# A change to a kernel

A Trainium2 kernel in raw Bass. Each change is traced through the code before it is run; then its result is given, and at the end why.

## The inputs

The reference program's inputs, by name, type and shape:

~~~text
L0_attn_x: float32 [8, 1024, 256]
L0_attn_W_attn: float32 [768, 256]
L0_attn_b_attn: float32 [768]
L0_attn_W_proj: float32 [256, 256]
L0_attn_b_proj: float32 [256]
L0_attn_rel_emb: float32 [32, 16]
L0_ffn_in_proj_w: float32 [768, 256]
L0_ffn_in_proj_b: float32 [768]
L0_ffn_out_proj_w: float32 [256, 256]
L0_ffn_out_proj_b: float32 [256]
L0_ffn_ln1_g: float32 [256]
L0_ffn_ln1_b: float32 [256]
L0_ffn_ln2_g: float32 [256]
L0_ffn_ln2_b: float32 [256]
L0_ffn_wg: float32 [256, 8]
L0_ffn_w1: float32 [8, 256, 1024]
L0_ffn_b1: float32 [8, 1024]
L0_ffn_w2: float32 [8, 1024, 256]
L0_ffn_b2: float32 [8, 256]
~~~

## The kernel

This version passes the check below. Parts that the changes do not touch are left out, as marked.

~~~python
from contextlib import ExitStack
import numpy as np
import concourse.bass as bass
from concourse import mybir
F32 = mybir.dt.float32
BF16 = mybir.dt.bfloat16
I32 = mybir.dt.int32
U32 = mybir.dt.uint32
ALU = mybir.AluOpType
ACT = mybir.ActivationFunctionType
AX = mybir.AxisListType
P = 128
B, T, C = 8, 1024, 256
S = B * T
KB = C // P
TILES = S // P
GT = 4
GW = GT * P
# ... lines 19 to 22 left out
NE = 8
FF = 1024
CAP = S // NE
AH = 16
AD = C // AH
HG = 4
NHG = AH // HG
# ... lines 30 to 33 left out
    half = NBUCKET // 2
# ... lines 35 to 39 left out
class Core:
    def __init__(self, nc, ctx):
        self.nc, self.ctx = nc, ctx
        self.ps = ctx.enter_context(nc.psum_tensor("banks", [P, 8, 512], F32))
        self.indirect = [ctx.enter_context(nc.semaphore(f"indirect{i}")) for i in range(8)]
    def keep(self, name, shape, dt=F32):
        return self.ctx.enter_context(self.nc.sbuf_tensor(name, shape, dt))
class Phase(ExitStack):
    def __init__(self, core, name):
        super().__init__()
        self.core, self.name, self.sems = core, name, []
    def sb(self, name, shape, dt=F32):
        return self.enter_context(self.core.nc.sbuf_tensor(f"{self.name}_{name}", shape, dt))
    def sem(self, name):
        sem = self.enter_context(self.core.nc.semaphore(f"{self.name}_{name}"))
        self.sems.append(sem)
        return sem
    def block(self):
        self.callback(self._clear)
        return self.enter_context(self.core.nc.Block())
    def _clear(self):
        for sem in self.sems:
            self.core.nc.gpsimd.sem_clear(sem)
        self.core.nc.all_engine_barrier()
def wait_apart(eng, sem, value):
    eng.wait_ge(sem, value)
    if not isinstance(value, int):
        eng.nop(nofuse=True)
def row_bcast(ap_1d, n):
    return bass.AP(tensor=ap_1d.tensor, offset=ap_1d.offset, ap=[[0, P], [1, n]])
def groups(eng, count, lo, hi, body):
    for g in range(lo):
        body(g, g % 2)
    with eng.Fori(lo // 2, (count - hi) // 2) as it:
        for u in range(2):
            body(it * 2 + u, u)
    for g in range(count - hi, count):
        body(g, g % 2)
def under(g, k):
# ... lines 79 to 86 stand in the diff
    core.before = core.keep("before", [P, P])
    core.ones = core.keep("ones", [P, P])
    core.winT = core.keep("winT", [P, KB, 3 * C])
    core.woutT = core.keep("woutT", [P, KB, C])
    core.wattnT = core.keep("wattnT", [P, KB, 3 * C])
    core.wprojT = core.keep("wprojT", [P, KB, C])
    core.wg = core.keep("wg", [P, KB, NE])
    core.rows = {k: core.keep("row_" + k, [P, C]) for k in
                 ("ffn_v", "ffn_out", "ln1_g", "ln1_b", "ln2_g", "ln2_b", "attn_v", "proj")}
    core.ffn_qk_b = core.keep("ffn_qk_b", [P, 4])
    core.attn_qk_b = core.keep("attn_qk_b", [P, 4])
    core.mhalf = core.keep("mhalf", [P, GT])
    starts = bucket_starts()
    order = [(b, s) for b, s in enumerate(starts) if s is not None]
# ... lines 101 to 107 stand in the diff
        line = ph.sb("line", [AH, 2, 3 * P])
        zero = ph.sb("zero", [AH, P])
        col = ph.sb("col", [P, P], I32)
        coli = ph.sb("coli", [P, P], I32)
        colf = ph.sb("colf", [P, P])
        s_w, s_emb, s_rows, s_line, s_near, s_neard, s_flip = (
            ph.sem(x) for x in ("w", "emb", "rows", "line", "near", "neard", "flip"))
        s_pool, s_dve, s_ident, s_tps, s_tsb, s_linesb = (
            ph.sem(x) for x in ("pool", "dve", "ident", "tps", "tsb", "linesb"))
        jobs = []
        for m in range(6):
            jobs.append((m, core.winT, m * P))
        for m in range(2):
            jobs.append((6 + m, core.woutT, m * P))
        for m in range(6):
            jobs.append((8 + m, core.wattnT, m * P))
        for m in range(2):
            jobs.append((14 + m, core.wprojT, m * P))
        block = ph.block()
        @block.sync
        def _(sp):
# ... lines 129 to 144 stand in the diff
            for way in range(2):
# ... lines 146 to 151 stand in the diff
            for at, w in ((0, 2 * P), (2 * P, P)):
                sp.dma_start(neardT[:, :, at:at + w].rearrange("h p k -> p h k"), toeplitz[:, AH:2 * AH, 0:w]
# ... lines 154 to 159 stand in the diff
            nc.gpsimd.memset(core.ones[:, :], 1.0).then_inc(s_pool, 1)
            pool.wait_ge(s_pool, 2)
            nc.gpsimd.affine_select(out=core.ident[:, :], in_=core.ident[:, :], compare_op=ALU.not_equal, fill=1.0,
                                    base=0, pattern=[[-1, P]], channel_multiplier=1).then_inc(s_ident, 1)
            nc.gpsimd.affine_select(out=core.before[:, :], in_=core.ones[:, :], compare_op=ALU.is_gt, fill=0.0,
                                    base=0, pattern=[[1, P]], channel_multiplier=-1).then_inc(s_pool, 1)
            nc.gpsimd.iota(col[:, :], pattern=[[1, P]], base=P, channel_multiplier=-1).then_inc(s_ident, 1)
            nc.gpsimd.memset(flip[:, :], 0.0).then_inc(s_pool, 1)
            pool.wait_ge(s_pool, 4)
            nc.gpsimd.affine_select(out=flip[:, :], in_=flip[:, :], compare_op=ALU.not_equal, fill=1.0,
                                    base=1 - P, pattern=[[1, P]], channel_multiplier=1).then_inc(s_flip, 1)
            nc.gpsimd.memset(core.mhalf[:, :], -0.5).then_inc(s_pool, 1)
        @block.vector
        def _(dve):
            n = [0]
            def link(ins):
# ... lines 176 to 181 stand in the diff
            for j, (b, lo) in enumerate(order):
                hi = order[j + 1][1] if j + 1 < len(order) else 2 * P
                w, at = hi - lo, 2 * P - hi
                while w:
                    step = min(w, P)
                    nc.vector.tensor_scalar(line[:, 0, at:at + step], zero[:, 0:step], rel[:, b:b + 1], None, ALU.add)
                    at, w = at + step, w - step
                w, at = hi - lo + (hi == 2 * P), P - 1 + lo
                while w:
                    step = min(w, P)
                    nc.vector.tensor_scalar(line[:, 1, at:at + step], zero[:, 0:step], rel[:, b:b + 1], None, ALU.add)
                    at, w = at + step, w - step
            nc.vector.memset(line[:, 1, 0:P - 1], BIG).then_inc(s_linesb, 1)
            nc.vector.memset(line[:, 0, 2 * P:3 * P], BIG).then_inc(s_linesb, 1)
            dve.wait_ge(s_ident, 2)
            link(nc.vector.tensor_copy(core.identb[:, :], core.ident[:, :]))
            link(nc.vector.tensor_scalar(coli[:, :], col[:, :], 15, None, ALU.bitwise_and))
            link(nc.vector.tensor_copy(colf[:, :], coli[:, :]))
            for h in range(FH):
                link(nc.vector.tensor_scalar(core.mask[:, h * P:(h + 1) * P], colf[:, :], 1.0, -BIG, ALU.min, ALU.mult))
# ... lines 202 to 216 stand in the diff
            pe.wait_ge(s_w, 64)
            for i, (slot, _, _) in enumerate(jobs):
                if i >= 4:
                    pe.wait_ge(s_tsb, i - 3)
                for k in range(KB):
# ... lines 222 to 227 stand in the diff
                pe.wait_ge(s_tsb, i - 3)
# ... lines 229 to 327 stand in the diff
    y1g = y1d.rearrange("(p t) c -> p (t c)", p=P)
    with Phase(core, name) as ph:
        xin = ph.sb("xin", [P, 2, GT, C])
        xres = ph.sb("xres", [P, 2, GT, C])
        xT = ph.sb("xT", [P, 2, KB, GW])
        qT = ph.sb("qT", [P, 2, 2, GW])
# ... lines 334 to 346 left out
        s_load = [ph.sem("load0"), ph.sem("load1")]
        s_store = [ph.sem("store0"), ph.sem("store1")]
        (s_xst, s_xmv, s_xve, s_xrs, s_xn, s_xres, s_xTps, s_xTsb, s_qkps, s_qsb, s_ksb, s_vps, s_vsb,
         s_sps, s_negm, s_exp, s_rinv, s_pn, s_pTps, s_pTsb, s_ops, s_osb, s_yps, s_res, s_yst, s_ymv, s_yve, s_yrs,
         s_yn, s_ymul, s_y1, s_yTps, s_yTsb, s_lgps, s_lgsb, s_kz) = (ph.sem(x) for x in (
# ... lines 352 to 354 left out
        bank = [core.ps[:, i, :] for i in range(8)]
        TR, QK, VY, SC, PT, OO = (0, 1), 2, 3, (4, 5), 6, 7
        def exist(n):
            return not under(n, 1), not isinstance(n, int) or n < NG - 1, not isinstance(n, int) or n < NG - 2
        block = ph.block()
        @block.sync
        def _(sp):
            def store(n, u):
                sp.wait_ge(s_y1, n + 1)
                sp.dma_start(y1g[:, bass.ds(n * GT * C, GT * C)], y1[:, u, :, :].rearrange(
                    "p t c -> p (t c)")).then_inc(s_store[u], 16)
            def body(n, u):
                if not under(n, 2):
                    sp.wait_ge(s_xres, n - 1)
                    sp.wait_ge(s_xTps, 2 * n - 2)
                sp.dma_start(xin[:, u, :, :].rearrange("p t c -> p (t c)"),
                             xg[:, bass.ds(n * GT * C, GT * C)]).then_inc(s_load[u], 16)
                if not under(n, 3):
                    store(n - 3, 1 - u)
            groups(sp, NG, 4, 0, body)
# ... lines 375 to 537 left out
        def _(act):
# ... lines 539 to 545 left out
            def xT_out(n, u):
                for k in range(KB):
                    act.wait_ge(s_xTps, 2 * n + k + 1)
                    nc.scalar.copy(xT[:, u, k, :], bank[TR[k]]).then_inc(s_xTsb, 1)
            def yT_out(n):
                for k in range(KB):
                    act.wait_ge(s_yTps, 2 * n + k + 1)
                    nc.scalar.copy(y1T[:, k, :], bank[TR[k]]).then_inc(s_yTsb, 1)
# ... lines 554 to 590 left out
        def _(dve):
            def x_stats(n, u):
# ... lines 593 to 601 left out
                nc.vector.tensor_scalar(xve[:, :], xmv[:, :, 1], EPS, None, ALU.add).then_inc(s_xve, 1)
# ... lines 603 to 608 left out
            def y_stats(n):
# ... lines 610 to 618 left out
                nc.vector.tensor_scalar(yve[:, :], ymv[:, :, 1], EPS, None, ALU.add).then_inc(s_yve, 1)
# ... lines 620 to 632 left out
            def normalise(n, t):
# ... lines 634 to 636 left out
                nc.vector.tensor_tensor(prob[:, t % 2, :, :], prob[:, t % 2, :, :], over(rinv[:, t % 2, :], P, 2),
                                        ALU.mult).then_inc(s_pn, 1)
# ... lines 639 to 641 left out
            def q_out(n, u, j):
                dve.wait_ge(s_qkps, 4 * n + j + 1)
                nc.vector.tensor_scalar(qT[:, u, j, :], bank[QK], core.ffn_qk_b[:, j:j + 1], FD ** -0.5,
                                        ALU.add, ALU.mult).then_inc(s_qsb, 1)
            def v_out(n, u, h):
                dve.wait_ge(s_vps, 2 * n + h + 1)
                nc.vector.tensor_tensor(vv[:, u, 2 * h:2 * h + 2, :], bank[VY].rearrange("p (t c) -> p t c", t=2),
                                        over(core.rows["ffn_v"][:, :], 2, 1), ALU.add).then_inc(s_vsb, 1)
            def y_out(n, u, h):
                dve.wait_ge(s_yps, 2 * n + h + 1)
                dve.wait_ge(s_xres, n + 1)
                nc.vector.tensor_tensor(res[:, 2 * h:2 * h + 2, :], bank[VY].rearrange("p (t c) -> p t c", t=2),
                                        xres[:, u, 2 * h:2 * h + 2, :], ALU.add).then_inc(s_res, 1)
# ... lines 655 to 707 left out
        def _(pool):
# ... lines 709 to 714 left out
            def y_scale(n, u):
                pool.wait_ge(s_yn, n + 1)
                nc.gpsimd.tensor_tensor(y1[:, u, :, :], y1[:, u, :, :], over(core.rows["ln1_g"][:, :], GT, 1),
                                        ALU.mult).then_inc(s_ymul, 1)
            def y_shift(n, u):
                pool.wait_ge(s_ymul, n + 1)
                nc.gpsimd.tensor_tensor(y1[:, u, :, :], y1[:, u, :, :], over(core.rows["ln1_b"][:, :], GT, 1),
                                        ALU.add).then_inc(s_y1, 1)
            def x_bias(n, u):
# ... lines 724 to 726 left out
                nc.gpsimd.tensor_tensor(xres[:, u, :, :], xin[:, u, :, :], over(core.rows["ffn_out"][:, :], GT, 1),
                                        ALU.add).then_inc(s_xres, 1)
# ... lines 729 to 731 left out
            def body(n, u):
                prev, nxt, nxt2 = exist(n)
                if prev:
                    y_rstd(n - 1)
                    y_scale(n - 1, 1 - u)
                    y_shift(n - 1, 1 - u)
                if nxt2:
                    x_rstd(n + 2)
                if nxt:
                    x_bias(n + 1, 1 - u)
# ... lines 742 to 745 left out
def route(core, name, logits, slot, gate):
    nc = core.nc
    with Phase(core, name) as ph:
# ... lines 749 to 760 left out
        s_dve, s_iota, s_dif, s_ex, s_rt, s_base, s_drt, s_dbase = (ph.sem(x) for x in (
            "dve", "iota", "dif", "ex", "rt", "base", "drt", "dbase"))
        bank = [core.ps[:, i, :] for i in range(8)]
        block = ph.block()
        @block.gpsimd
        def _(pool):
            nc.gpsimd.iota(ei[:, :], pattern=[[1, NE]], base=0, channel_multiplier=0).then_inc(s_iota, 1)
        @block.scalar
        def _(act):
            act.wait_ge(s_dif, 1)
            nc.scalar.activation(ex[:, :, :], dif[:, :, :], ACT.Exp).then_inc(s_ex, 1)
        @block.tensor
        def _(pe):
            pe.wait_ge(s_rt, 1)
            nc.tensor.matmul(bank[0][:, 0:NE], core.before[:, :], rowtot[:, 0:NE], start=True, stop=True)
            nc.tensor.matmul(bank[1][:, 0:NE], core.ones[:, :], rowtot[:, 0:NE], start=True, stop=True).then_inc(s_base, 1)
            pe.wait_ge(s_drt, 1)
            nc.tensor.matmul(bank[2][:, 0:1], core.before[:, :], rowtot[:, NE:NE + 1], start=True, stop=True).then_inc(s_dbase, 1)
# ... lines 779 to 838 left out
def dispatch(core, name, y1d, disp, slot, base):
# ... lines 840 to 842 left out
    with Phase(core, name) as ph:
        ring = ph.sb("ring", [P, RING, GT, C])
        s_load = [ph.sem(f"load{i}") for i in range(RING)]
        s_sent = core.indirect[0:RING]
        block = ph.block()
        @block.sync
        def _(sp):
            for n in range(NG):
                if n >= RING:
                    sp.wait_ge(s_sent[n % RING], base + 16 * GT * (n // RING))
                sp.dma_start(ring[:, n % RING, :, :].rearrange("p t c -> p (t c)"),
                             y1g[:, n * GT * C:(n + 1) * GT * C]).then_inc(s_load[n % RING], 16)
        @block.gpsimd
        def _(pool):
            for n in range(NG):
                pool.wait_ge(s_load[n % RING], 16 * (n // RING + 1))
                for t in range(GT):
                    i = n * GT + t
                    pool.indirect_dma_start(disp, bass.IndirectOffsetOnAxis(ap=slot[:, i:i + 1], axis=0),
                                            ring[:, n % RING, t, :], None).then_inc(s_sent[n % RING], 16)
            for r in range(RING):
                pool.wait_ge(s_sent[r], base + 16 * TILES // RING)
def experts(core, name, disp, zd, w12d, b12d):
    nc = core.nc
    with Phase(core, name) as ph:
        w12 = ph.sb("w12", [P, KB, NE * C])
        b12 = ph.sb("b12", [P, NE * C])
        s_w = ph.sem("w")
# ... lines 871 to 873 left out
        s_load = [ph.sem("load0"), ph.sem("load1")]
        s_store = [ph.sem("store0"), ph.sem("store1")]
        s_tps, s_tsb0, s_tsb1, s_zps, s_zsb = (ph.sem(x) for x in ("tps", "tsb0", "tsb1", "zps", "zsb"))
        bank = [core.ps[:, i, :] for i in range(8)]
        rows = disp.rearrange("(g p t) c -> g p (t c)", p=P, t=GT)
        outs = zd.rearrange("(g p t) c -> g p (t c)", p=P, t=GT)
        block = ph.block()
        @block.sync
        def _(sp):
            def body(n, u):
                if not under(n, 2):
                    sp.wait_ge(s_tps, 2 * (n - 1))
                if under(n, 1):
                    sp.dma_start(w12[:, :, :].rearrange("p k c -> p (k c)"), w12d).then_inc(s_w, 16)
                    sp.dma_start(b12[:, :], b12d).then_inc(s_w, 16)
                sp.dma_start(xs[:, u, :, :].rearrange("p t c -> p (t c)"), rows[bass.ds(n, 1), :, :].rearrange(
                    "o p c -> p (o c)")).then_inc(s_load[u], 16)
            groups(sp, NG, 2, 0, body)
        @block.tensor
        def _(pe):
            def transposes(n, u):
# ... lines 895 to 898 left out
                for k in range(KB):
# ... lines 900 to 902 left out
                    mm.then_inc(s_tps, 1)
# ... lines 904 to 917 left out
            pe.wait_ge(s_w, 32)
            def body(n, u):
                if not (isinstance(n, int) and n == NG - 1):
                    transposes(n + 1, 1 - u)
                products(n, u)
            groups(pe, NG, 2, 2, body)
        @block.scalar
        def _(act):
            def xT_out(n, u):
                act.wait_ge(s_tps, 2 * n + 1)
                nc.scalar.copy(xT[:, u, 0, :], bank[2 * u]).then_inc(s_tsb0, 1)
            xT_out(0, 0)
            def body(n, u):
                if not (isinstance(n, int) and n == NG - 1):
                    xT_out(n + 1, 1 - u)
                act.wait_ge(s_zsb, 2 * n + 2)
                act.dma_start(outs[bass.ds(n, 1), :, :].rearrange("o p c -> p (o c)"),
                              z[:, u, :, :].rearrange("p t c -> p (t c)")).then_inc(s_store[u], 16)
# ... lines 936 to 939 left out
        def _(dve):
            def xT_out(n, u):
                dve.wait_ge(s_tps, 2 * n + 2)
                nc.vector.tensor_copy(xT[:, u, 1, :], bank[2 * u + 1]).then_inc(s_tsb1, 1)
            xT_out(0, 0)
            dve.wait_ge(s_w, 32)
            def body(n, u):
                if not (isinstance(n, int) and n == NG - 1):
                    xT_out(n + 1, 1 - u)
                if not under(n, 2):
                    dve.wait_ge(s_store[u], (n - u) * 8)
                for h in range(2):
                    dve.wait_ge(s_zps, 2 * n + h + 1)
                    nc.vector.tensor_tensor(z[:, u, 2 * h:2 * h + 2, :],
                                            bank[4 + h].rearrange("p (t c) -> p t c", t=2),
                                            over(b12[:, bass.ds((n - u) * (C // 2), C)], 2, 1),
                                            ALU.add).then_inc(s_zsb, 1)
            groups(dve, NG, 2, 2, body)
def combine(core, name, x, y1d, zd, out, slot, gate, base):
# ... lines 959 to 961 left out
    with Phase(core, name) as ph:
# ... lines 963 to 970 left out
        s_ld = [ph.sem(f"ld{i}") for i in range(RING)]
        s_out = [ph.sem(f"out{i}") for i in range(RING)]
        s_sum, s_st, s_mv, s_ve, s_sd, s_rs, s_norm, s_inv, s_xb, s_fin = (ph.sem(n) for n in (
            "sum", "st", "mv", "ve", "sd", "rs", "norm", "inv", "xb", "fin"))
        s_scaled = ph.sem("scaled")
        block = ph.block()
        @block.gpsimd
        def _(pool):
            def x_bias(n):
                r = n % RING
                pool.wait_ge(s_ld[r], (n - r) * 8 + 32)
                nc.gpsimd.tensor_tensor(xr[:, r, :, :], xr[:, r, :, :], over(core.rows["ln2_b"][:, :], GT, 1),
                                        ALU.add).then_inc(s_xb, 1)
# ... lines 984 to 1009 left out
            def body(n, r):
                if not under(n, RING):
                    sp.wait_ge(s_fin, n - RING + 1)
                for src, dst in ((grp[1], y), (grp[0], xr)):
                    sp.dma_start(dst[:, r, :, :].rearrange("p t c -> p (t c)"),
                                 src[:, bass.ds(n * GT * C, GT * C)]).then_inc(s_ld[r], 16)
                if not under(n, 3):
                    store(n - 3, (r - 3) % RING)
# ... lines 1018 to 1028 left out
            def body(n, r):
                if not (isinstance(n, int) and n == NG - 1):
                    root(n + 1, r + 1)
                act.wait_ge(s_rs, n + 1)
                for t in range(GT):
                    ins = nc.scalar.activation(res[:, r, t, :], res[:, r, t, :], ACT.Identity,
                                               bias=nb[:, r % 2, t:t + 1], scale=rs[:, r % 2, t:t + 1])
                ins.then_inc(s_norm, 1)
# ... lines 1037 to 1078 left out
            def body(n, r):
                factors(n, r)
                if not (isinstance(n, int) and n == NG - 1):
                    sums(n + 1, r + 1)
                if not under(n, 1):
                    scale(n - 1, r - 1)
                    finish(n - 1, r - 1)
# ... lines 1086 to 1088 left out
def attention_qkv(core, x, qd, kd, vall):
    nc = core.nc
    rows = x.rearrange("(g t p) c -> g p t c", p=P, t=GT)
    with Phase(core, "qkv") as ph:
# ... lines 1093 to 1097 left out
        s_load = [ph.sem("load0"), ph.sem("load1")]
        s_store = [ph.sem(f"store{j}") for j in range(4)]
        (s_xst, s_xmv, s_xve, s_xrs, s_xn, s_tps, s_tsb0, s_tsb1, s_qkps, s_f, s_hi, s_r, s_mid, s_lo, s_vps, s_vsb) = (
            ph.sem(x) for x in ("xst", "xmv", "xve", "xrs", "xn", "tps", "tsb0", "tsb1", "qkps", "f", "hi", "r",
# ... lines 1102 to 1106 left out
        block = ph.block()
        @block.sync
        def _(sp):
            def load(n, u):
                if not under(n, 2):
                    sp.wait_ge(s_tps, 2 * (n - 1))
# ... lines 1113 to 1116 left out
            def body(n, u):
                if exist(n)[1]:
                    load(n + 2, u)
                for j in range(4):
                    sp.wait_ge(s_lo, 4 * n + j + 1)
                    dst = (qd, kd)[j // 2][bass.ds((n - u) * P + (j % 2) * P, P), :, u * GW:(u + 1) * GW]
                    sp.dma_start(dst, part[:, j, :, :]).then_inc(s_store[j], 16)
# ... lines 1124 to 1127 left out
        def _(pe):
            def transposes(n, u):
# ... lines 1130 to 1133 left out
                for k in range(KB):
# ... lines 1135 to 1137 left out
                    mm.then_inc(s_tps, 1)
# ... lines 1139 to 1162 left out
        def _(act):
            def xT_out(n, u):
                act.wait_ge(s_tps, 2 * n + 1)
                nc.scalar.copy(xT[:, u, 0, :], bank[0]).then_inc(s_tsb0, 1)
            def high(n, j):
# ... lines 1168 to 1170 left out
                nc.scalar.copy(part[:, j, 0, :], f[:, j, :]).then_inc(s_hi, 1)
            def middle(n, j):
                act.wait_ge(s_r, 4 * n + j + 1)
                nc.scalar.copy(part[:, j, 1, :], f[:, j, :]).then_inc(s_mid, 1)
            xT_out(0, 0)
            def body(n, u):
                high(n, 0)
                high(n, 1)
                middle(n, 0)
                if exist(n)[0]:
                    xT_out(n + 1, 1 - u)
                high(n, 2)
                middle(n, 1)
                high(n, 3)
                middle(n, 2)
                middle(n, 3)
            groups(act, NG, 2, 2, body)
        @block.vector
        def _(dve):
            def x_stats(n, u):
# ... lines 1191 to 1199 left out
                nc.vector.tensor_scalar(xve[:, :], xmv[:, :, 1], EPS, None, ALU.add).then_inc(s_xve, 1)
# ... lines 1201 to 1206 left out
            def value(n, j):
# ... lines 1208 to 1210 left out
                nc.vector.tensor_scalar(f[:, j, :], bank[QK[j]], core.attn_qk_b[:, j:j + 1],
                                        -(AD ** -0.5) if j < 2 else 1.0, ALU.add, ALU.mult).then_inc(s_f, 1)
# ... lines 1213 to 1215 left out
            def xT_out(n, u):
                dve.wait_ge(s_tps, 2 * n + 2)
                nc.vector.tensor_copy(xT[:, u, 1, :], bank[1]).then_inc(s_tsb1, 1)
            def v_out(n, u, h):
                dve.wait_ge(s_vps, 2 * n + h + 1)
                j = u * GT + 2 * h
                nc.vector.tensor_tensor(
# ... lines 1223 to 1225 left out
                    ALU.add).then_inc(s_vsb, 1)
# ... lines 1227 to 1256 left out
            def body(n, u):
                for j in range(4):
                    pool.wait_ge(s_mid, 4 * n + j + 1)
                    nc.gpsimd.tensor_tensor(part[:, j, 2, :], f[:, j, :], part[:, j, 1, :], ALU.subtract).then_inc(s_lo, 1)
                if exist(n)[1]:
                    x_rstd(n + 2)
# ... lines 1263 to 1275 left out
    half = QB // 2
# ... lines 1277 to 1289 left out
def attention_core(core, qd, kd, neard, neardT, lowd, vall):
# ... lines 1291 to 1312 left out
        half, _, ii = step(s)
# ... lines 1314 to 1324 left out
    with Phase(core, "attn") as ph:
# ... lines 1326 to 1337 left out
        s_load = [ph.sem(f"load{i}") for i in range(3)]
        s_bT = [ph.sem(f"bT{i}") for i in range(3)]
        s_near = [ph.sem(f"near{hh}") for hh in range(HG)]
        s_part = [ph.sem("part0"), ph.sem("part1")]
        s_lowd = [ph.sem("lowd0"), ph.sem("lowd1")]
        s_row = [ph.sem("row0"), ph.sem("row1")]
        s_fin = [ph.sem("fin0"), ph.sem("fin1")]
        (s_vz, s_one, s_vb, s_bz, s_lz, s_S, s_low, s_lowT, s_chain, s_ST, s_exp, s_PV, s_Osb, s_Y, s_rinv,
         s_marked, s_seed) = (
            ph.sem(x) for x in ("vz", "one", "vb", "bz", "lz", "S", "low", "lowT", "chain", "ST", "exp", "PV", "Osb",
# ... lines 1348 to 1358 left out
        block = ph.block()
        @block.sync
        def _(sp):
# ... lines 1362 to 1383 left out
            def rows(n, u, half):
# ... lines 1385 to 1399 left out
            def body(n, u):
                if not (isinstance(n, int) and n + 2 >= NU):
                    load(n + 2, (u + 2) % 3)
                if not last(n):
                    rows(*after(n, u), 0)
                if not (isinstance(n, int) and n + 2 >= NU):
                    near(n + 2)
                if not last(n):
                    rows(*after(n, u), 1)
            triples(sp, NU, 3, 2, body)
        @block.tensor
        def _(pe):
# ... lines 1412 to 1423 left out
            def tile(n, u, t):
# ... lines 1425 to 1433 left out
                at = 0
# ... lines 1435 to 1441 left out
            def weigh_v(n, u, g):
# ... lines 1443 to 1449 left out
                for i in range(TILES_OF[g]):
                    at = 0
# ... lines 1452 to 1491 left out
        def _(act):
            def seed(n, u, t):
                pieces = TILE[t][4]
                if t == 0:
                    act.wait_ge(s_bT[u], (n - u) * 64 // 3 + 64 if isinstance(n, int) else (n - u) // 3 * 64 + 64)
# ... lines 1497 to 1502 left out
                else:
                    nc.scalar.copy(tbank[t % 2][:, 3 * P:4 * P], bias[:, 0, 0:P])
                    nc.scalar.copy(tbank[t % 2][:, 0:3 * P], near).then_inc(s_seed, 1)
# ... lines 1506 to 1518 left out
            def copy_o(n, half):
# ... lines 1520 to 1522 left out
                nc.scalar.copy(oT[:, :], obank[half]).then_inc(s_Osb, 1)
            def body(n, u):
                for t in range(NT):
                    exps(n, u, t)
                    if t == COPY_AT[0]:
                        copy_o(n, 0)
                    if t == COPY_AT[1] and not under(n, 1):
                        copy_o(n - 1, 1)
# ... lines 1531 to 1537 left out
        def _(dve):
# ... lines 1539 to 1555 left out
            def finish(n, half):
# ... lines 1557 to 1560 left out
                nc.vector.tensor_tensor(
# ... lines 1562 to 1564 left out
                    over(rinv[:, half, :, :].rearrange("p i h -> p (i h)"), AD, 2), ALU.mult).then_inc(s_fin[half], 1)
# ... lines 1566 to 1574 left out
            def body(n, u):
                for t in range(NT):
                    if not last(n):
                        for s in STEPS_AT[t]:
                            minimum(n + 1, s)
                        for half in range(2):
                            if t == LOW_AT[half]:
                                turn_low(n + 1, half)
                    if t == FIN_AT[0]:
                        finish(n, 0)
                    if t == FIN_AT[1] and not under(n, 1):
                        finish(n - 1, 1)
# ... lines 1587 to 1589 left out
        def _(pool):
# ... lines 1591 to 1595 left out
            def parts(n, half):
# ... lines 1597 to 1600 left out
                nc.gpsimd.tensor_copy(lowp[:, half, 0, :], lowT[:, half, :]).then_inc(s_chain, 1)
                wait_apart(pool, s_chain, count + 1)
                nc.gpsimd.tensor_tensor(lowr[:, half, :], lowT[:, half, :], lowp[:, half, 0, :],
                                        ALU.subtract).then_inc(s_chain, 1)
                wait_apart(pool, s_chain, count + 2)
                nc.gpsimd.tensor_copy(lowp[:, half, 1, :], lowr[:, half, :]).then_inc(s_chain, 1)
                wait_apart(pool, s_chain, count + 3)
# ... lines 1608 to 1618 left out
            def body(n, u):
                if not last(n):
                    values(*after(n, u))
                    parts(n + 1, 0)
                    parts(n + 1, 1)
            triples(pool, NU, 3, 2, body)
def attention_out(core, x, vall, out):
    nc = core.nc
    rows, outs = (a.rearrange("(g t p) c -> g p t c", p=P, t=GT) for a in (x, out))
    with Phase(core, "proj") as ph:
# ... lines 1629 to 1631 left out
        s_load = [ph.sem("load0"), ph.sem("load1")]
        s_store = [ph.sem("store0"), ph.sem("store1")]
        s_y, s_xb, s_tps, s_tsb0, s_tsb1, s_ops, s_osb = (ph.sem(x) for x in (
            "y", "xb", "tps", "tsb0", "tsb1", "ops", "osb"))
        bank = [core.ps[:, i, :] for i in range(8)]
        block = ph.block()
        @block.sync
        def _(sp):
            def body(n, u):
                if not under(n, 2):
                    sp.wait_ge(s_store[u], (n - u) * 8)
                sp.dma_start(xr[:, u, :, :], rows[bass.ds(n, 1), :, :, :].rearrange(
                    "o p t c -> p (o t) c")).then_inc(s_load[u], 16)
            groups(sp, NG, 2, 0, body)
        @block.gpsimd
        def _(pool):
            def body(n, u):
                if not under(n, 2):
                    pool.wait_ge(s_tps, 2 * (n - 1))
                nc.gpsimd.tensor_copy(y[:, u, :, :].rearrange("p t (g d) -> p t g d", g=NHG),
                                      vall[:, bass.ds((n - u) * 2, NHG), u * GT:(u + 1) * GT, :].rearrange(
                                          "p g t d -> p t g d")).then_inc(s_y, 1)
            groups(pool, NG, 2, 0, body)
        @block.tensor
        def _(pe):
            def transposes(n, u):
# ... lines 1658 to 1661 left out
                for k in range(KB):
# ... lines 1663 to 1665 left out
                    mm.then_inc(s_tps, 1)
# ... lines 1667 to 1681 left out
            groups(pe, NG, 2, 2, body)
        @block.scalar
        def _(act):
            def yT_out(n, u):
                act.wait_ge(s_tps, 2 * n + 1)
                nc.scalar.copy(yT[:, u, 0, :], bank[2 * u]).then_inc(s_tsb0, 1)
            yT_out(0, 0)
            def body(n, u):
                if not (isinstance(n, int) and n == NG - 1):
                    yT_out(n + 1, 1 - u)
                act.wait_ge(s_osb, 2 * n + 2)
                act.dma_start(outs[bass.ds(n, 1), :, :, :].rearrange("o p t c -> p (o t) c"),
                              xr[:, u, :, :]).then_inc(s_store[u], 16)
            groups(act, NG, 2, 2, body)
# ... lines 1696 to 1698 left out
        def _(dve):
            def yT_out(n, u):
                dve.wait_ge(s_tps, 2 * n + 2)
                nc.vector.tensor_copy(yT[:, u, 1, :], bank[2 * u + 1]).then_inc(s_tsb1, 1)
            yT_out(0, 0)
            def body(n, u):
                if not (isinstance(n, int) and n == NG - 1):
                    yT_out(n + 1, 1 - u)
                dve.wait_ge(s_load[u], (n - u) * 8 + 16)
                nc.vector.tensor_tensor(xr[:, u, :, :], xr[:, u, :, :], over(core.rows["proj"][:, :], GT, 1),
                                        ALU.add).then_inc(s_xb, 1)
                dve.wait_ge(s_xb, n + 1)
                for h in range(2):
                    dve.wait_ge(s_ops, 2 * n + h + 1)
                    nc.vector.tensor_tensor(xr[:, u, 2 * h:2 * h + 2, :],
                                            bank[4 + h].rearrange("p (t c) -> p t c", t=2),
                                            xr[:, u, 2 * h:2 * h + 2, :], ALU.add).then_inc(s_osb, 1)
            groups(dve, NG, 2, 2, body)
def ffn(core, name, x, y1d, disp, zd, w12d, b12d, out, base):
    with Phase(core, name) as ph:
# ... lines 1719 to 1724 left out
        experts(core, name + "_e", disp, zd, w12d, b12d)
        combine(core, name + "_c", x, y1d, zd, out, slot, gate, base)
def macaron(nc, d, out):
# ... lines 1728 to 1730 left out
    y = out.rearrange("b t c -> (b t) c")
    x1, x2, y1d, disp, zd = (scratch(n, (S, C)) for n in ("x1", "x2", "y1d", "disp", "zd"))
    w12d, b12d = scratch("w12d", (P, KB * NE * C)), scratch("b12d", (P, NE * C))
    qd, kd = (scratch(n, (B * C, 3, T), BF16) for n in ("qparts", "kparts"))
    relrow = scratch("relrow", (AH, 2, 3 * P))
    neard = scratch("neard", (AH, P, 2 * P))
    neardT = scratch("neardT", (AH, P, 3 * P))
# ... lines 1738 to 1745 stand in the diff
            attention_qkv(core, x1, qd, kd, vall)
            attention_core(core, qd, kd, neard, neardT, lowd, vall)
            attention_out(core, x1, vall, x2)
        ffn(core, "ffn2", x2, y1d, disp, zd, w12d, b12d, y, 16 * TILES // 4)
_INS = ["L0_attn_x", "L0_attn_W_attn", "L0_attn_b_attn", "L0_attn_W_proj", "L0_attn_b_proj", "L0_attn_rel_emb",
        "L0_ffn_in_proj_w", "L0_ffn_in_proj_b", "L0_ffn_out_proj_w", "L0_ffn_out_proj_b", "L0_ffn_ln1_g",
        "L0_ffn_ln1_b", "L0_ffn_ln2_g", "L0_ffn_ln2_b", "L0_ffn_wg", "L0_ffn_w1", "L0_ffn_b1", "L0_ffn_w2",
        "L0_ffn_b2"]
# ... lines 1754 to 1770 left out
~~~

## The check

Each version is built for the chip and then run in the instruction-level simulator with its race detector on. The run must end, and the outputs must be finite and agree with the reference within bounds. A version can fail by a data race, a semaphore race, a deadlock, NaN or inf, wrong values, a read of memory that it has not written, or a refusal by the build. The simulator fills memory that was never written with NaN and refuses most reads of bytes that still belong to an earlier tile. The race detector takes semaphore waits and drains, with what follows from them, as order. Queue order serves between TensorE's matmuls and transposes, except in the row-tile case below; on another engine it does not order a compute instruction's write after an earlier compute instruction's read, whatever the distance. It also counts as data races, when nothing orders them, two engines on one PSUM bank and 32-partition quadrant, reads included; two matmuls from different row tiles of one tiling mode into one bank and quadrant; and two Pool instructions in which different Q7 cores both read or both write the same 16 partitions, the cores being counted from each operand's start partition. A wait on an engine's compute instruction covers its earlier compute instructions. Most reads of SBUF or PSUM bytes last written under another tensor's name are refused, padding included.

## Change 1, to the kernel above

~~~diff
--- before.py
+++ after.py
@@ -79,8 +79,9 @@
     return isinstance(g, int) and g < k
 def over(ap, count, at):
     return ap.unsqueeze(at).to_broadcast(list(ap.shape[:at]) + [count] + list(ap.shape[at:]))
-def prepare_constants(core, d, relrow, neard, neardT):
+def prepare(core, d, relrow, neard, neardT, w12d, b12d):
     nc = core.nc
+    FB = FF // P
     core.ident = core.keep("ident", [P, P])
     core.identb = core.keep("identb", [P, P], BF16)
     core.mask = core.keep("mask", [P, 4 * P], BF16)
@@ -101,7 +102,20 @@
     with Phase(core, "const") as ph:
         wraw = ph.sb("wraw", [P, 16, C])
         hankel = ph.sb("hankel", [P, 2 * AH, 2 * P])
-        toeplitz = ph.sb("toeplitz", [P, 2 * AH, 2 * P])
+        toeplitz = hankel
+        WB = 4
+        w1 = ph.sb("w1", [P, WB, KB, FF])
+        w2 = ph.sb("w2", [P, WB, FB, C])
+        b1raw = ph.sb("b1raw", [NE * FB, P])
+        w1T = ph.sb("w1T", [P, 2, FB, C])
+        b1T = ph.sb("b1T", [P, NE * FB])
+        acc = ph.sb("acc", [P, 2, C])
+        b2r = ph.sb("b2r", [P, NE * C])
+        w12 = ph.sb("w12", [P, KB, NE * C])
+        b12 = ph.sb("b12", [P, NE * C])
+        s_ew = [ph.sem(f"ew{i}") for i in range(WB)]
+        s_b2, s_b1, s_etps, s_etsb, s_w12ps, s_w12sb, s_chain, s_acc, s_b12ps, s_b12sb, s_kept, s_b1ps, s_b1sb = (
+            ph.sem(x) for x in ("b2", "b1", "etps", "etsb", "w12ps", "w12sb", "chain", "acc", "b12ps", "b12sb", "kept", "b1ps", "b1sb"))
         flip = ph.sb("flip", [P, P])
         embT = ph.sb("embT", [AH, NBUCKET])
         rel = ph.sb("rel", [AH, NBUCKET])
@@ -129,16 +143,14 @@
             for k, (name, at, n) in enumerate((("L0_ffn_in_proj_w", 0, 6), ("L0_ffn_out_proj_w", 6, 2),
                                                ("L0_attn_W_attn", 8, 6), ("L0_attn_W_proj", 14, 2))):
                 sp.dma_start(wraw[:, at:at + n, :], d[name].rearrange("(m p) c -> p m c", p=P)).then_inc(s_w, 16)
-            sp.dma_start(core.wg[:, :, :], d["L0_ffn_wg"].rearrange("(k p) e -> p k e", p=P)).then_inc(s_rows, 16)
-            for dst, src, n in (("ffn_v", d["L0_ffn_in_proj_b"][2 * C:3 * C], C), ("ffn_out", d["L0_ffn_out_proj_b"], C),
-                                ("ln1_g", d["L0_ffn_ln1_g"], C), ("ln1_b", d["L0_ffn_ln1_b"], C),
-                                ("ln2_g", d["L0_ffn_ln2_g"], C), ("ln2_b", d["L0_ffn_ln2_b"], C),
-                                ("attn_v", d["L0_attn_b_attn"][2 * C:3 * C], C), ("proj", d["L0_attn_b_proj"], C)):
-                sp.dma_start(core.rows[dst][:, :], row_bcast(src, n)).then_inc(s_rows, 16)
-            with nc.allow_non_contiguous_dma("small transposed loads"):
-                sp.dma_start(embT[:, :], d["L0_attn_rel_emb"].rearrange("b h -> h b")).then_inc(s_emb, 16)
-                sp.dma_start(core.ffn_qk_b[:, :], d["L0_ffn_in_proj_b"][0:2 * C].rearrange("(j p) -> p j", p=P)).then_inc(s_emb, 16)
-                sp.dma_start(core.attn_qk_b[:, :], d["L0_attn_b_attn"][0:2 * C].rearrange("(j p) -> p j", p=P)).then_inc(s_emb, 16)
+            def experts(e):
+                u = e % WB
+                if e >= WB:
+                    sp.wait_ge(s_w12ps, e - WB + 1)
+                    sp.wait_ge(s_acc, e - WB + 1)
+                sp.dma_start(w1[:, u, :, :], d["L0_ffn_w1"][e, :, :].rearrange("(k p) f -> p k f", p=P)).then_inc(s_ew[u], 16)
+                sp.dma_start(w2[:, u, :, :], d["L0_ffn_w2"][e, :, :].rearrange("(k p) c -> p k c", p=P)).then_inc(s_ew[u], 16)
+            sp.dma_start(b2r[:, :], row_bcast(d["L0_ffn_b2"].rearrange("e c -> (e c)"), NE * C)).then_inc(s_b2, 16)
             sp.wait_ge(s_linesb, 2)
             sp.dma_start(relrow, line[:, :, :]).then_inc(s_line, 16)
             sp.wait_ge(s_line, 16)
@@ -146,6 +158,12 @@
                 for h in range(AH):
                     src = bass.AP(tensor=relrow.tensor, offset=(h * 2 + way) * 3 * P, ap=[[1, P], [1, 2 * P]])
                     sp.dma_start(hankel[:, way * AH + h, :], src).then_inc(s_near, 16)
+            for e in range(WB, NE):
+                experts(e)
+            sp.wait_ge(s_w12sb, NE)
+            sp.dma_start(w12d, w12[:, :, :].rearrange("p k c -> p (k c)")).then_inc(s_kept, 16)
+            sp.wait_ge(s_b12sb, NE)
+            sp.dma_start(b12d, b12[:, :]).then_inc(s_kept, 16)
             sp.wait_ge(s_tsb, len(jobs) + AH // 2)
             sp.dma_start(neard.rearrange("h p k -> p h k"), toeplitz[:, 0:AH, :]).then_inc(s_neard, 16)
             sp.wait_ge(s_tsb, len(jobs) + AH)
@@ -154,6 +172,7 @@
                              ).then_inc(s_neard, 16)
             sp.wait_ge(s_neard, 48)
             sp.wait_ge(s_rows, 16 * 9)
+            sp.wait_ge(s_kept, 32)
         @block.gpsimd
         def _(pool):
             nc.gpsimd.memset(core.ident[:, :], 0.0).then_inc(s_pool, 1)
@@ -176,6 +195,10 @@
                 n[0] += 1
                 ins.then_inc(s_dve, 1)
                 dve.wait_ge(s_dve, n[0])
+            def b12_out(e):
+                dve.wait_ge(s_b12ps, e + 1)
+                nc.vector.tensor_tensor(b12[:, e * C:(e + 1) * C], core.ps[:, 5, 0:C], b2r[:, e * C:(e + 1) * C],
+                                        ALU.add).then_inc(s_b12sb, 1)
             link(nc.vector.memset(zero[:, :], 0.0))
             dve.wait_ge(s_emb, 48)
             link(nc.vector.tensor_scalar(rel[:, :], embT[:, :], -1.0, embT[:, NBUCKET - 1:NBUCKET], ALU.mult, ALU.add))
@@ -202,15 +225,49 @@
             dve.wait_ge(s_rows, 16 * 9)
             link(nc.vector.tensor_scalar(core.rows["ln2_g"][:, :], core.rows["ln2_g"][:, :], 0.5, None, ALU.mult))
             link(nc.vector.tensor_scalar(core.rows["ln2_b"][:, :], core.rows["ln2_b"][:, :], 0.5, None, ALU.mult))
-            for i, (_, dst, at) in enumerate(jobs):
-                dve.wait_ge(s_tps, i + 1)
-                nc.vector.tensor_copy(dst[:, :, at:at + P],
-                                      core.ps[:, i % 4, 0:KB * P].rearrange("p (k c) -> p k c", k=KB)).then_inc(s_tsb, 1)
+            dve.wait_ge(s_b1ps, 1)
+            nc.vector.tensor_copy(b1T[:, :], core.ps[:, 7, 0:NE * FB]).then_inc(s_b1sb, 1)
+            dve.wait_ge(s_b1sb, 1)
+            dve.wait_ge(s_b2, 16)
+            for e in range(NE):
+                u, v = e % 2, e % WB
+                dve.wait_ge(s_ew[v], e // WB * 32 + 32)
+                if e >= 2:
+                    dve.wait_ge(s_b12ps, e - 1)
+                nc.vector.tensor_scalar(acc[:, u, :], w2[:, v, 0, :], b1T[:, e * FB:e * FB + 1], None, ALU.mult).then_inc(s_chain, 1)
+                for fb in range(1, FB):
+                    dve.wait_ge(s_chain, e * (FB - 1) + fb)
+                    nc.vector.scalar_tensor_tensor(out=acc[:, u, :], in0=w2[:, v, fb, :], scalar=b1T[:, e * FB + fb:e * FB + fb + 1],
+                                                   in1=acc[:, u, :], op0=ALU.mult, op1=ALU.add
+                                                   ).then_inc(s_chain if fb < FB - 1 else s_acc, 1)
+                if e:
+                    b12_out(e - 1)
+            b12_out(NE - 1)
             for i in range(len(jobs), len(jobs) + AH):
                 dve.wait_ge(s_tps, i + 1)
                 h = 2 * (i - len(jobs))
                 nc.vector.tensor_copy(toeplitz[:, h:h + 2, :], core.ps[:, i % 4, :].rearrange(
                     "p (h k) -> p h k", h=2)).then_inc(s_tsb, 1)
+        @block.scalar
+        def _(act):
+            for i, (_, dst, at) in enumerate(jobs):
+                act.wait_ge(s_tps, i + 1)
+                nc.scalar.copy(dst[:, :, at:at + P],
+                               core.ps[:, i % 4, 0:KB * P].rearrange("p (k c) -> p k c", k=KB)).then_inc(s_tsb, 1)
+            def w12_out(e):
+                act.wait_ge(s_w12ps, e + 1)
+                nc.scalar.copy(w12[:, :, e * C:(e + 1) * C], core.ps[:, 4 + e % 2 * 2, :].rearrange(
+                    "p (k c) -> p k c", k=KB)).then_inc(s_w12sb, 1)
+            for e in range(NE):
+                for q in range(4):
+                    act.wait_ge(s_etps, e * 4 + q + 1)
+                    if e >= 2:
+                        act.wait_ge(s_w12ps, e - 1)
+                    nc.scalar.copy(w1T[:, e % 2, 2 * q:2 * q + 2, :], core.ps[:, q, :].rearrange(
+                        "p (f c) -> p f c", f=2)).then_inc(s_etsb, 1)
+                if e:
+                    w12_out(e - 1)
+            w12_out(NE - 1)
         @block.tensor
         def _(pe):
             pe.wait_ge(s_ident, 1)
@@ -222,6 +279,44 @@
                     mm = nc.tensor.transpose(core.ps[:, i % 4, k * P:(k + 1) * P], wraw[:, slot, k * P:(k + 1) * P],
                                              core.ident[:, :])
                 mm.then_inc(s_tps, 1)
+            pe.wait_ge(s_b1, 16)
+            nc.tensor.transpose(core.ps[:, 7, 0:NE * FB], b1raw[:, :], core.ident[0:NE * FB, 0:NE * FB]).then_inc(s_b1ps, 1)
+            pe.wait_ge(s_tsb, len(jobs))
+            def turn(e):
+                pe.wait_ge(s_ew[e % WB], e // WB * 32 + 32)
+                for q in range(4):
+                    if e:
+                        pe.wait_ge(s_etsb, e * 4 - 3 + q)
+                    for fb in range(2 * q, 2 * q + 2):
+                        for k in range(KB):
+                            at = (fb % 2 * KB + k) * P
+                            mm = nc.tensor.transpose(core.ps[:, q, at:at + P], w1[:, e % WB, k, fb * P:(fb + 1) * P],
+                                                     core.ident[:, :])
+                    mm.then_inc(s_etps, 1)
+            def product(e):
+                pe.wait_ge(s_etsb, e * 4 + 4)
+                if e >= 2:
+                    pe.wait_ge(s_w12sb, e - 1)
+                for k in range(KB):
+                    for fb in range(FB):
+                        mm = nc.tensor.matmul(core.ps[:, 4 + e % 2 * 2, k * C:(k + 1) * C], w1T[:, e % 2, fb, k * P:(k + 1) * P],
+                                              w2[:, e % WB, fb, :], start=(fb == 0), stop=(fb == FB - 1))
+                mm.then_inc(s_w12ps, 1)
+            def bias_sum(e):
+                pe.wait_ge(s_acc, e + 1)
+                if e:
+                    pe.wait_ge(s_b12sb, e)
+                nc.tensor.matmul(core.ps[:, 5, 0:C], core.ones[:, :], acc[:, e % 2, :], start=True, stop=True
+                                 ).then_inc(s_b12ps, 1)
+            turn(0)
+            for e in range(NE):
+                if e + 1 < NE:
+                    turn(e + 1)
+                product(e)
+                if e:
+                    bias_sum(e - 1)
+            bias_sum(NE - 1)
+            pe.wait_ge(s_etsb, 4 * NE)
             pe.wait_ge(s_flip, 1)
             pe.wait_ge(s_near, 32 * AH)
             for i in range(len(jobs), len(jobs) + AH):
@@ -229,99 +324,6 @@
                 h = 2 * (i - len(jobs))
                 nc.tensor.matmul(core.ps[:, i % 4, :], flip[:, :], hankel[:, h:h + 2, :], start=True,
                                  stop=True).then_inc(s_tps, 1)
-def prepare_experts(core, d, w12d, b12d):
-    nc = core.nc
-    FB = FF // P
-    with Phase(core, "experts") as ph:
-        w12 = ph.sb("w12", [P, KB, NE * C])
-        b12 = ph.sb("b12", [P, NE * C])
-        s_kept = ph.sem("kept")
-        w1 = ph.sb("w1", [P, 2, KB, FF])
-        w2 = ph.sb("w2", [P, 2, FB, C])
-        w1T = ph.sb("w1T", [P, FB, C])
-        b1T = ph.sb("b1T", [P, NE, FB])
-        b1w = ph.sb("b1w", [P, FB, P])
-        b2r = ph.sb("b2r", [P, NE * C])
-        s_w = [ph.sem("w0"), ph.sem("w1")]
-        s_b2, s_b1, s_tps, s_tsb, s_w12ps, s_w12sb, s_b1w, s_b12ps, s_b12sb = (
-            ph.sem(x) for x in ("b2", "b1", "tps", "tsb", "w12ps", "w12sb", "b1w", "b12ps", "b12sb"))
-        block = ph.block()
-        @block.sync
-        def _(sp):
-            sp.dma_start(b2r[:, :], row_bcast(d["L0_ffn_b2"].rearrange("e c -> (e c)"), NE * C)).then_inc(s_b2, 16)
-            def body(e, u):
-                if not under(e, 2):
-                    sp.wait_ge(s_b12ps, e - 1)
-                sp.dma_start(w1[:, u, :, :], d["L0_ffn_w1"][bass.ds(e, 1), :, :].rearrange(
-                    "o (k p) f -> p (o k) f", p=P)).then_inc(s_w[u], 16)
-                sp.dma_start(w2[:, u, :, :], d["L0_ffn_w2"][bass.ds(e, 1), :, :].rearrange(
-                    "o (k p) c -> p (o k) c", p=P)).then_inc(s_w[u], 16)
-            with nc.allow_non_contiguous_dma("small transposed loads"):
-                for e in range(NE):
-                    sp.dma_start(b1T[:, e, :], d["L0_ffn_b1"][e, :].rearrange("(k p) -> p k", p=P)).then_inc(s_b1, 16)
-            groups(sp, NE, 2, 0, body)
-            sp.wait_ge(s_w12sb, NE)
-            sp.dma_start(w12d, w12[:, :, :].rearrange("p k c -> p (k c)")).then_inc(s_kept, 16)
-            sp.wait_ge(s_b12sb, NE)
-            sp.dma_start(b12d, b12[:, :]).then_inc(s_kept, 16)
-            sp.wait_ge(s_kept, 32)
-        @block.tensor
-        def _(pe):
-            def body(e, u):
-                half = e // 2 if isinstance(e, int) else None
-                pe.wait_ge(s_w[u], (e - u) * 16 + 32)
-                for q in range(4):
-                    if not under(e, 1):
-                        pe.wait_ge(s_tsb, e * 4 - 3 + q)
-                    for fb in range(2 * q, 2 * q + 2):
-                        for k in range(KB):
-                            at = (fb % 2 * KB + k) * P
-                            mm = nc.tensor.transpose(core.ps[:, q, at:at + P], w1[:, u, k, fb * P:(fb + 1) * P],
-                                                     core.ident[:, :])
-                    mm.then_inc(s_tps, 1)
-                pe.wait_ge(s_tsb, e * 4 + 4)
-                if not under(e, 1):
-                    pe.wait_ge(s_w12sb, e)
-                for k in range(KB):
-                    for fb in range(FB):
-                        mm = nc.tensor.matmul(core.ps[:, 4, k * C:(k + 1) * C], w1T[:, fb, k * P:(k + 1) * P],
-                                              w2[:, u, fb, :], start=(fb == 0), stop=(fb == FB - 1))
-                mm.then_inc(s_w12ps, 1)
-                pe.wait_ge(s_b1w, e + 1)
-                if not under(e, 1):
-                    pe.wait_ge(s_b12sb, e)
-                for fb in range(FB):
-                    mm = nc.tensor.matmul(core.ps[:, 5, 0:C], b1w[:, fb, :], w2[:, u, fb, :],
-                                          start=(fb == 0), stop=(fb == FB - 1))
-                mm.then_inc(s_b12ps, 1)
-            groups(pe, NE, 2, 0, body)
-        def copy_w1T(eng, copy, e, q):
-            eng.wait_ge(s_tps, e * 4 + q + 1)
-            if not under(e, 1):
-                eng.wait_ge(s_w12ps, e)
-            copy(w1T[:, 2 * q:2 * q + 2, :], core.ps[:, q, :].rearrange("p (f c) -> p f c", f=2)).then_inc(s_tsb, 1)
-        @block.scalar
-        def _(act):
-            def body(e, u):
-                act.wait_ge(s_w12ps, e + 1)
-                nc.scalar.copy(w12[:, :, bass.ds(e * C, C)],
-                               core.ps[:, 4, :].rearrange("p (k c) -> p k c", k=KB)).then_inc(s_w12sb, 1)
-            groups(act, NE, 2, 0, body)
-        @block.vector
-        def _(dve):
-            dve.wait_ge(s_b1, 16 * NE)
-            dve.wait_ge(s_b2, 16)
-            def body(e, u):
-                if not under(e, 1):
-                    dve.wait_ge(s_b12ps, e)
-                nc.vector.tensor_copy(b1w[:, :, :], b1T[:, bass.ds(e, 1), :].rearrange("p o f -> p (o f)")
-                                      .unsqueeze(2).to_broadcast([P, FB, P])).then_inc(s_b1w, 1)
-                for q in range(4):
-                    copy_w1T(dve, nc.vector.tensor_copy, e, q)
-                dve.wait_ge(s_b12ps, e + 1)
-                nc.vector.tensor_tensor(b12[:, bass.ds(e * C, C)], core.ps[:, 5, 0:C], b2r[:, bass.ds(e * C, C)],
-                                        ALU.add).then_inc(s_b12sb, 1)
-            groups(dve, NE, 2, 0, body)
 def ffn_attention(core, name, x, y1d, logits):
     nc = core.nc
     xg = x.rearrange("(p t) c -> p (t c)", p=P)
@@ -1738,8 +1740,7 @@
     lowd = scratch("lowd", (2 * B * NHG, LOW_PARTS, HG * T // 2), BF16)
     with ExitStack() as ctx:
         core = Core(nc, ctx)
-        prepare_constants(core, d, relrow, neard, neardT)
-        prepare_experts(core, d, w12d, b12d)
+        prepare(core, d, relrow, neard, neardT, w12d, b12d)
         ffn(core, "ffn1", x, y1d, disp, zd, w12d, b12d, x1, 0)
         with Phase(core, "attention") as ph:
             vall = ph.sb("vall", [P, B * NHG, QB, HG * AD])
~~~

### Trace

1. The hunks, in order.
   - `prepare_constants` becomes `prepare`, with `w12d, b12d` and `FB = FF // P` = 8.
   - The const phase: `toeplitz = hankel`; new `w1`, `w2`, `b1raw`, `w1T`, `b1T`, `acc`, `b2r`, `w12`, `b12`; semaphores `s_ew[0..3]` and thirteen more.
   - Sync: the loads of `core.wg`, the eight `core.rows`, `embT`, `core.ffn_qk_b` and `core.attn_qk_b` go; `experts(e)` is defined; `b2r` is loaded on `s_b2`.
   - Sync, later: `experts(e)` for `range(WB, NE)`, stores of `w12` and `b12` on `s_kept`, and a last wait on `s_kept`.
   - Vector: `b12_out`; the job copies go; the `b1T` copy, the `acc` chain and bank 5 evacuation come in.
   - Scalar: a new block with the job copies, `w1T` copies and `w12_out`.
   - Tensor: a `b1raw` transpose into bank 7, `turn` (banks 0 to 3), `product` (banks 4 and 6), `bias_sum` (bank 5).
   - `prepare_experts` and its call go.

2. Space. Kept tensors per partition: `ident` 512, `identb` 256, `mask` 1024, `before` 512, `ones` 512, the four weight tensors 16384, `wg` 64, rows 8192, small ones 48: 27504 bytes. Phase: `wraw` 16384, `hankel` 32768, `w1` 4·2·1024·4 = 32768, `w2` 4·8·256·4 = 32768, `w1T` 16384, `w12` 16384, `b2r` and `b12` 8192 each, `acc` 2048, `line` 3072, and `b1raw`, `b1T`, `flip`, `zero`, `col`, `coli`, `colf`, `embT`, `rel` about 3.6 KB. The total is near 200,000 bytes. The Trainium skill, on the SBUF page, gives about 208 KiB usable, 212,992 bytes. It fits with more than 12 KB free.

3. Operands. The new transposes are fp32 into fp32 banks, at most 128 columns each; `product` writes 256 columns at column 0 or 256 of one bank; `bias_sum` writes 256 columns. `scalar_tensor_tensor` reads SBUF only. `b12_out` has one PSUM input. The 64-partition transpose uses a 64 by 64 identity slice. Nothing illegal appears.

4. Alias `toeplitz = hankel`. For pair h, the matmul reads `hankel[:, h:h + 2, :]` and increments `s_tps`; Vector then writes `toeplitz[:, h:h + 2, :]` after `dve.wait_ge(s_tps, i + 1)`. Each pair is read before it is overwritten, and later matmuls read other pairs. This closes.

5. Job transposes and copies. PE waits `s_w` 64, and the four weight loads on `s_w` remain. Job 0 goes to bank 0, `s_tps` 1; ACT copies, `s_tsb` 1. Job 4 waits `s_tsb` 1 before it reuses bank 0; job 15 waits 12. ACT is the only one to increment `s_tsb` until all 16 copies are waited on by `pe.wait_ge(s_tsb, len(jobs))`. Bank use is ordered.

6. Removed loads: who fills `embT` and the rows now? The waits still stand: `dve.wait_ge(s_emb, 48)`, `dve.wait_ge(s_rows, 16 * 9)`, and `sp.wait_ge(s_rows, 16 * 9)`. The old increments were three of 16 on `s_emb` and nine of 16 on `s_rows`, all on Sync and all deleted.
   - Sync in the new version: four `s_w` loads, `b2r` on `s_b2`, `sp.wait_ge(s_linesb, 2)`, then the relrow and hankel transfers, experts 4 to 7, and the stores. None increments `s_emb` or `s_rows`.
   - GpSimd: memsets, selects and an iota on `s_pool`, `s_ident`, `s_flip`. No DMA.
   - Scalar: only `nc.scalar.copy` lines, with `s_tsb`, `s_etsb` and `s_w12sb`. No DMA.
   - Vector and PE: no DMA.

7. Could an unseen line hold these loads? The diff's offsets answer this. The shifts entering successive hunks are +1 at 101, +14 at 129, +12 at 146, +18 at 154, +19 at 176, +23 at 202, +57 at 222 and +95 at 229. Each equals the sum of the preceding growth: for instance 16 to 14 lines turns 14 into 12, and 15 to 49 turns 23 into 57. No added line lies between hunks, and the old lines between them are printed in this function. The loads have no replacement.

8. The same question for the new data. `pe.wait_ge(s_b1, 16)` needs a load of `b1raw`; no line writes `b1raw` or increments `s_b1`. `turn(0)` waits `s_ew[0]` 32, and `experts(e)` is called only for e = 4 to 7. Expert 4 itself waits `s_w12ps` 1 and `s_acc` 1, which need expert 0. Experts 0 to 3 are loaded nowhere, so even with the constants in place that loop would not start.

9. The stopping point of each engine. Vector runs `memset(zero)`, waits `s_dve` 1, then stops at `s_emb` 48 with the value 0. It never increments `s_linesb`, so Sync stops at `sp.wait_ge(s_linesb, 2)`. PE finishes the 16 jobs, since ACT copies them, and stops at `s_b1` 16. ACT stops at `s_etps` 1. GpSimd finishes and then meets the end of the block, where the others never arrive.

10. Could another fault be met before the stop? The instructions that run are the weight loads, the `b2r` load, the GpSimd set-up, one Vector memset, the job transposes and their ACT copies. `wraw` is written before `s_w` 64 and `core.ident` before `s_ident` 1. The unwritten `b1raw`, `embT`, `w1` and `w2` all sit behind unmet waits, so no NaN read occurs.

11. Possible later questions, such as the `acc` double buffer: expert 2 overwrites slot 0 after `s_b12ps` 1, which closes the read by `bias_sum(0)`. `w1T` slot reuse waits `s_w12ps` e − 1. These look ordered but are not reached.

12. Weighing: space and operand checks close, and the executed prefix is ordered. The unmet waits on `s_emb`, `s_b1` and `s_ew[0]` are certain on every schedule, with no printed increment able to meet them. The forecast is a hang in the const phase, with Vector stopped first at `s_emb` 48.

Verdict before the run: it deadlocks (chance of passing: 2 in 100).

### Result

The version deadlocked.

~~~text
DeadlockException: Deadlock detected!
simulate(): machine quiescent with 28 timeline(s) still parked — deadlock:
  core 0 I-141: parked on SemWait { wait: SyncWait { sync_type: semaphore, id: 126, ant_name: Some("const_emb"), wait_mode: sem_ge_imm, wait_value: Some(48), wait_reg: None }, receive_overhead_ns: 7 }
  core 0 I-452: parked on SemWait { wait: SyncWait { sync_type: semaphore, id: 114, ant_name: Some("const_etps"), wait_mode: sem_ge_imm, wait_value: Some(1), wait_reg: None }, receive_overhead_ns: 8 }
[cut]
~~~

## Trying a fix

Steps 6 and 8 found it. I-141, parked on const_emb for 48, is Vector's `dve.wait_ge(s_emb, 48)`; the one on const_etps for 1 is ACT's first `s_etps` wait. The message is cut there. Sync must regain the twelve constant loads and gain `b1raw` and experts 0 to 3.

~~~diff
--- before.py
+++ after.py
@@ -152,4 +152,17 @@
                 sp.dma_start(w2[:, u, :, :], d["L0_ffn_w2"][e, :, :].rearrange("(k p) c -> p k c", p=P)).then_inc(s_ew[u], 16)
             sp.dma_start(b2r[:, :], row_bcast(d["L0_ffn_b2"].rearrange("e c -> (e c)"), NE * C)).then_inc(s_b2, 16)
+            with nc.allow_non_contiguous_dma("small transposed loads"):
+                sp.dma_start(embT[:, :], d["L0_attn_rel_emb"].rearrange("b h -> h b")).then_inc(s_emb, 16)
+                sp.dma_start(core.ffn_qk_b[:, :], d["L0_ffn_in_proj_b"][0:2 * C].rearrange("(j p) -> p j", p=P)).then_inc(s_emb, 16)
+                sp.dma_start(core.attn_qk_b[:, :], d["L0_attn_b_attn"][0:2 * C].rearrange("(j p) -> p j", p=P)).then_inc(s_emb, 16)
+            sp.dma_start(b1raw[:, :], d["L0_ffn_b1"].rearrange("e (k p) -> (e k) p", p=P)).then_inc(s_b1, 16)
+            sp.dma_start(core.wg[:, :, :], d["L0_ffn_wg"].rearrange("(k p) e -> p k e", p=P)).then_inc(s_rows, 16)
+            for dst, src, n in (("ffn_v", d["L0_ffn_in_proj_b"][2 * C:3 * C], C), ("ffn_out", d["L0_ffn_out_proj_b"], C),
+                                ("ln1_g", d["L0_ffn_ln1_g"], C), ("ln1_b", d["L0_ffn_ln1_b"], C),
+                                ("ln2_g", d["L0_ffn_ln2_g"], C), ("ln2_b", d["L0_ffn_ln2_b"], C),
+                                ("attn_v", d["L0_attn_b_attn"][2 * C:3 * C], C), ("proj", d["L0_attn_b_proj"], C)):
+                sp.dma_start(core.rows[dst][:, :], row_bcast(src, n)).then_inc(s_rows, 16)
+            for e in range(WB):
+                experts(e)
             sp.wait_ge(s_linesb, 2)
             sp.dma_start(relrow, line[:, :, :]).then_inc(s_line, 16)
~~~

The loads precede Sync's first wait and supply 48 on `s_emb`, 144 on `s_rows`, 16 on `s_b1` and 32 on each `s_ew`. Experts 0 to 3 need no wait, so experts 4 to 7 can follow. Row e·8 + fb of `b1raw` matches the columns used of `b1T`. No tile is added. The merged phase now runs for the first time; its bank, `acc` and `w1T` reuse recounts as ordered, so the remaining risk is a hidden fault there or the new `rearrange`. Chance of passing: 87 in 100.

The patched version passed the check.

The run confirms that the added loads end the deadlock and that the merged phase meets the check; the patched version was not run on a chip. The patch cures the fault, adds no wait and gives up no part of the change. "Sync must regain" is too strong: the waits need the increments, and a block of another engine that may issue DMAs, such as ACT's, could issue these loads. The single hunk passed as a whole; the placement of each load was not tested alone.

## Why change 1 failed

A wait for a count can end only if instructions that do not themselves depend on that wait raise the semaphore to the count. The rule comes from the code, and the run bears it out.

Before the change, Sync issued the constant loads ahead of its first wait. In `prepare_experts`, `if not under(e, 2):` let the first two slots load without a wait.

A chip would hang too: the Trainium skill, on debugging hangs, names unsatisfiable semaphore waits as a cause. Chip behaviour: not run.

The trace in hindsight. The forecast was right, and step 6 decided it by matching each kept wait with its deleted increments. Step 7's use of the hunk offsets recounts correctly and excludes a hidden replacement. Step 8 found the missing `s_b1` and `s_ew` sources, and the patched version supplies both. Step 9's Vector and ACT stops match the two printed waits, while its Sync and PE stops rest on the code, since the message is cut. The failing run left step 11's orders unreached; the patched version ran them and passed. Steps 6 and 8 hold.

To carry over. When a change moves loads or merges a phase into another, list every kept or new semaphore wait and find increments that reach its value from instructions that do not themselves depend on that wait, including the first ring-slot loads that a loop starting at `WB` does not issue.
